# A change to a kernel

A Trainium2 kernel in Tile for eight cores. Each change is traced through the code before it is run; then its result is given, and at the end why.

## The inputs

From the reference program:

~~~python
kernel_name = 'mk_seq_preln_d2_jaxref_r4_ba83b3'
~~~

The reference program's inputs, by name, type and shape, before any split over the cores:

~~~text
L0_attn_x: bfloat16 [8, 512, 256]
L0_attn_Wq: bfloat16 [256, 256]
L0_attn_Aq: bfloat16 [256, 8]
L0_attn_Bq: bfloat16 [8, 256]
L0_attn_Wk: bfloat16 [256, 256]
L0_attn_Ak: bfloat16 [256, 8]
L0_attn_Bk: bfloat16 [8, 256]
L0_attn_Wv: bfloat16 [256, 256]
L0_attn_Av: bfloat16 [256, 8]
L0_attn_Bv: bfloat16 [8, 256]
L0_attn_Wp: bfloat16 [256, 256]
L0_ffn_gate_w: bfloat16 [8, 256]
L0_ffn_gate_bank: bfloat16 [8, 256, 512]
L0_ffn_up_bank: bfloat16 [8, 256, 512]
L0_ffn_down_bank: bfloat16 [8, 512, 256]
L1_attn_W_in: bfloat16 [3072, 256]
L1_attn_b_in: bfloat16 [3072]
L1_attn_W_out: bfloat16 [256, 1024]
L1_attn_b_out: bfloat16 [256]
L1_ffn_w_gate: bfloat16 [704, 256]
L1_ffn_w_up: bfloat16 [704, 256]
L1_ffn_w_down: bfloat16 [256, 704]
~~~

## The kernel

This version passes the check below.

~~~python
import numpy as np
from concourse import mybir
F32 = mybir.dt.float32
BF16 = mybir.dt.bfloat16
AF = mybir.ActivationFunctionType
ALU = mybir.AluOpType
AX = mybir.AxisListType
U16 = mybir.dt.uint16
T = 512
NT = 4
D = 256
GR = 128
Z_LO, Z_HI = 1e-25, 1e25
NE, NO = 8, 3
NSLOT = GR * (NE + NO)
ALL8 = ("core_a", "core_b", "hbm")
def input_shard_spec():
    return {
        "L0_attn_x": (ALL8, None, None),
        "L1_attn_W_in": (ALL8, None),
        "L1_attn_W_out": (None, ALL8),
        "L1_ffn_w_gate": (ALL8, None),
        "L1_ffn_w_up": (ALL8, None),
        "L1_ffn_w_down": (ALL8, None),
    }
def _bf16_split(v, n):
    import ml_dtypes
    parts, rest = [], np.asarray(v, np.float64)
    for _ in range(n):
        p = rest.astype(np.float32).astype(ml_dtypes.bfloat16)
        parts.append(p)
        rest = rest - p.astype(np.float64)
    return parts
def _consts():
    import ml_dtypes
    bf = ml_dtypes.bfloat16
    start = 2.0 ** (-(2.0 ** (-(np.log2(16) - 3))))
    slopes = np.array([start * start**i for i in range(16)])
    kaug = np.zeros((128, 4, T), bf)
    qaug = np.zeros((128, 1), np.float32)
    j = np.arange(T)
    for h in range(16):
        g, p = divmod(h, 4)
        parts = _bf16_split(-slopes[h] * j, 3)
        for r in range(3):
            kaug[32 * p + 16 + r, g, :] = parts[r]
    for p in range(4):
        qaug[32 * p + 16 : 32 * p + 19, 0] = 1.0
    f = np.arange(32, dtype=np.float32) / 31.0
    theta = (10000.0**f).astype(np.float32)
    pos = np.arange(T, dtype=np.float32)[None, :] / theta[:, None]
    cos = np.tile(np.cos(pos), (4, 1)).astype(bf)
    sn = np.sin(pos)
    sin = np.concatenate([sn, -sn, sn, -sn], 0).astype(bf)
    ident = np.eye(128).astype(bf)
    mask = (np.arange(128)[None, :] >= np.arange(128)[:, None]).astype(bf)
    tri = (np.arange(128)[None, :] > np.arange(128)[:, None]).astype(bf)
    identf = np.eye(128).astype(np.float32)
    mneg = np.where(np.arange(128)[None, :] > np.arange(128)[:, None], -1e30, 0.0).astype(bf)
    iota = np.tile(np.arange(GR * NE, dtype=np.uint16)[None, :], (128, 1))
    pidx = (np.arange(128)[:, None] + 128 * np.arange(NE)[None, :]).astype(np.float32)
    low = np.zeros((8, 8), np.float32)
    low[np.arange(8)[:, None] > np.arange(8)[None, :]] = 1.0
    sml = np.zeros((128, 88), np.float32)
    sml[:, 0:8] = np.arange(8, 0, -1)
    sml[:, 8:16] = GR * np.arange(8)
    sml[:, 16:80] = low.reshape(1, 64)
    sml[:, 80:88] = np.arange(8)
    cbf = np.concatenate([ident, mask, tri, mneg], 1)
    cs = np.concatenate([cos, sin], 1)
    cf = np.concatenate([qaug, pidx, sml, np.full((128, 4), -0.5, np.float32)], 1)
    return dict(cbf=cbf, cs=cs, cf=cf, identf=identf, iota=iota, kaug=kaug)
def kernel(tc, ins, outs):
    nc = tc.nc
    C = {k: nc.inline_tensor(v, name="cst_" + k) for k, v in _consts().items()}
    with tc.sbuf_pool(name="flags", bufs=1) as FP:
        rcs = FP.tile([128, 2, NT, 16], F32, name="rcs")
        flags = FP.tile([1, 8, 16], BF16, name="flags")
        bad = FP.tile([1, 1], F32, name="bad")
        badi = FP.tile([1, 1], mybir.dt.int32, name="badi")
        _body(tc, ins, outs[0], C, (rcs, flags, FP))
        nc.vector.tensor_reduce(out=bad[:], in_=flags[:].rearrange("p r f -> p (r f)"), axis=AX.X, op=ALU.max)
        nc.vector.tensor_copy(out=badi[:], in_=bad[:])
        rv = nc.values_load(badi[0:1, 0:1], min_val=0, max_val=1)
        with tc.If(rv > 0):
            _body(tc, ins, outs[0], C, None)
def _body(tc, ins, out, C, guard):
    import contextlib
    from concourse import bass
    nc = tc.nc
    with contextlib.ExitStack() as es:
        P1 = es.enter_context(tc.sbuf_pool(name="p1", bufs=1))
        W2 = es.enter_context(tc.sbuf_pool(name="w2", bufs=2))
        W4 = es.enter_context(tc.sbuf_pool(name="w4", bufs=5))
        PB = es.enter_context(tc.psum_pool(name="pb", bufs=2))
        PS = es.enter_context(tc.psum_pool(name="ps", bufs=1))
        p0cm = tc.sbuf_pool(name="p0", bufs=1)
        P0 = p0cm.__enter__()
        def big(dt=F32, n=1024):
            return PB.tile([128, n], dt, name="pbig", tag="pbig")
        flip = [0]
        def small(shape=(128, 512), dt=F32, tag="C"):
            if tag == "C":
                flip[0] ^= 1
                tag = "C%d" % flip[0]
            return PS.tile(list(shape), dt, name="ps" + tag, tag=tag)
        def cload(name, shape, dt, eng, pool=P1):
            t = pool.tile(shape, dt, name="c_" + name)
            eng.dma_start(out=t[:], in_=C[name][:])
            return t
        def sync_dep(a, b):
            tc.add_manual_dep(a.ins, b.ins.name, mybir.DependencyInfo(mybir.DependencyClass.Sync, mybir.DependencyReason.DATA), reason="order")
        warm = P0.tile([128, 1], F32, name="warm")
        nc.gpsimd.memset(warm[:], 1.0)
        nc.gpsimd.tensor_tensor(out=warm[:], in0=warm[:], in1=warm[:], op=ALU.pow)
        cbf = P1.tile([128, 4, 128], BF16, name="cbf")
        nc.scalar.dma_start(out=cbf[:].rearrange("p a b -> p (a b)"), in_=C["cbf"][:])
        ident, mask, tri, mneg = (cbf[:, i, :] for i in range(4))
        xb = P0.tile([128, NT, D], BF16, name="xb")
        nc.sync.dma_start(out=xb[:], in_=ins["L0_attn_x"][0].rearrange("(t p) d -> p t d", p=128))
        wnat = {n: P0.tile([128, 2, D], BF16, name="wnat" + n) for n in "qkv"}
        anat = P0.tile([128, 3, 2, 8], BF16, name="anat")
        bnat = P0.tile([8, 3, D], BF16, name="bnat")
        def ldw(n, eng):
            eng.dma_start(out=wnat[n][:], in_=ins["L0_attn_W" + n][:, :].rearrange("(c p) d -> p c d", p=128))
        def lda(n, eng):
            eng.dma_start(out=anat[:, "qkv".index(n)], in_=ins["L0_attn_A" + n][:, :].rearrange("(c p) r -> p c r", p=128))
            eng.dma_start(out=bnat[:, "qkv".index(n)], in_=ins["L0_attn_B" + n][:, :])
        ldw("q", nc.scalar)
        lda("q", nc.sync)
        lda("k", nc.sync)
        ldw("k", nc.sync)
        lda("v", nc.scalar)
        ldw("v", nc.scalar)
        cf = P1.tile([128, 101], F32, name="cf")
        nc.sync.dma_start(out=cf[:], in_=C["cf"][:])
        qaug, pidx, sml, mhalf = cf[:, 0:1], cf[:, 1:9], cf[:, 9:97], cf[:, 97:101]
        kaug = cload("kaug", [128, 4, T], BF16, nc.sync, P0)
        wp = P0.tile([128, 2, D], BF16, name="wp")
        nc.sync.dma_start(out=wp[:], in_=ins["L0_attn_Wp"][:, :].rearrange("(c p) d -> p c d", p=128))
        gw = P0.tile([8, D], BF16, name="gw")
        nc.sync.dma_start(out=gw[:], in_=ins["L0_ffn_gate_w"][:, :])
        win_s = P0.tile([128, 3, D], BF16, name="win_s")
        nc.sync.dma_start(out=win_s[:], in_=ins["L1_attn_W_in"][:, :].rearrange("(c p) d -> p c d", p=128))
        wo_s = P0.tile([128, 2, 128], BF16, name="wo_s")
        nc.sync.dma_start(out=wo_s[:], in_=ins["L1_attn_W_out"][:, :].rearrange("(c p) d -> p c d", p=128))
        NF = 512 + 704
        fw = P0.tile([88, NF], BF16, name="fw")
        bqk = P1.tile([24, 128], BF16, name="bqk")
        bo = P1.tile([1, D], BF16, name="bo")
        cs = P1.tile([128, 2 * T], BF16, name="cs")
        bT = P1.tile([128, 16], F32, name="bT")
        bvT = P1.tile([128, 8], BF16, name="bvT")
        crow = P1.tile([1, D], BF16, name="crow")
        cosT, sinT = cs[:, 0:T], cs[:, T : 2 * T]
        ones = P1.tile([128, 128], BF16, name="ones")
        nc.vector.memset(ones[:], 1.0)
        gball = P1.tile([128, 8, 2, 512], BF16, name="gball", tag="m0")
        uball = P1.tile([128, 8, 2, 512], BF16, name="uball", tag="m1")
        dball = P1.tile([128, 8, 4, D], BF16, name="dball", tag="m2")
        x = P1.tile([128, NT, D], F32, name="x")
        def ln_tile(t, tag):
            st = W2.tile([128, 6], F32, name="st", tag="st" + tag)
            mv = W2.tile([128, 2], F32, name="mv", tag="mv" + tag)
            nc.vector.bn_stats(out=st[:], in_=x[:, t, :])
            nc.vector.bn_aggr(out=mv[:], in_=st[:])
            rs = W2.tile([128, 1], F32, name="rs", tag="rs" + tag)
            nc.vector.tensor_scalar_add(rs[:], mv[:, 1:2], 1e-5)
            rstd = W2.tile([128, 1], F32, name="rstd", tag="rstd" + tag)
            nc.gpsimd.tensor_tensor(out=rstd[:], in0=rs[:], in1=mhalf[:, 0:1], op=ALU.pow)
            return mv, rstd
        def normalize(dst, t, tag, src=None):
            mv, rstd = ln_tile(t, tag)
            return nc.vector.tensor_scalar(out=dst, in0=x[:, t, :] if src is None else src, scalar1=mv[:, 0:1], scalar2=rstd[:, 0:1], op0=ALU.subtract, op1=ALU.mult)
        def transposed(dst, src, eng, tag="C"):
            pt = small((128, 2, 128), BF16, tag)
            for c in range(2):
                nc.tensor.transpose(pt[:, c, :], src[:, c * 128 : c * 128 + 128], ident)
            if eng is nc.scalar:
                return nc.scalar.copy(out=dst, in_=pt[:])
            return eng.tensor_copy(out=dst, in_=pt[:])
        wqk = {n: P0.tile([128, 2, 16, 32], BF16, name="wT" + n) for n in "qk"}
        for n in "qk":
            nc.gpsimd.memset(wqk[n][:], 0.0)
        wvT = P0.tile([128, 2, D], BF16, name="wTv")
        xn = P0.tile([128, NT, D], BF16, name="xn", tag="xn")
        xT0 = P0.tile([128, 2, T], BF16, name="xT", tag="xT")
        st = P0.tile([128, NT, 6], F32, name="st0")
        mv = P0.tile([128, NT, 2], F32, name="mv0")
        rs = P0.tile([128, NT], F32, name="rs0")
        rstd = P0.tile([128, NT], F32, name="rstd0")
        for t in range(NT):
            nc.vector.bn_stats(out=st[:, t, :], in_=xb[:, t, :])
        for t in range(NT):
            nc.vector.bn_aggr(out=mv[:, t, :], in_=st[:, t, :])
        nc.vector.tensor_scalar_add(rs[:], mv[:, :, 1], 1e-5)
        nc.gpsimd.tensor_tensor(out=rstd[:], in0=rs[:], in1=mhalf, op=ALU.pow)
        va = P0.tile([128, NT, 16, 17], BF16, name="va")
        nc.gpsimd.memset(va[:], 1.0)
        aT = P0.tile([8, 3, D], BF16, name="aT")
        pa = small((8, 3, D), BF16)
        for n in range(3):
            for c in range(2):
                nc.tensor.transpose(pa[:, n, c * 128 : (c + 1) * 128], anat[:, n, c, :], ident)
        nc.vector.tensor_scalar_mul(aT[:], pa[:], 2.0)
        for ni, n in enumerate("qkv"):
            pw = small((128, 2, D), tag="AB"[ni] if ni < 2 else "C")
            for kc in range(2):
                for oc in range(2):
                    nc.tensor.matmul(pw[:, kc, oc * 128 : oc * 128 + 128], lhsT=wnat[n][:, oc, kc * 128 : kc * 128 + 128], rhs=ident, start=kc + oc == 0, stop=False)
            for kc in range(2):
                nc.tensor.matmul(pw[:, kc, :], lhsT=bnat[:, ni, kc * 128 : kc * 128 + 128], rhs=aT[:, ni, :], start=False, stop=kc == 1)
            if n == "v":
                nc.scalar.copy(out=wvT[:], in_=pw[:])
            else:
                for kc in range(2):
                    (nc.scalar.copy if kc else nc.vector.tensor_copy)(out=wqk[n][:, kc, :, 0:16], in_=pw[:, kc, :].rearrange("p (h e) -> p h e", e=16))
        for t in range(NT):
            nc.vector.tensor_scalar(out=xn[:, t, :], in0=xb[:, t, :], scalar1=mv[:, t, 0:1], scalar2=rstd[:, t : t + 1], op0=ALU.subtract, op1=ALU.mult)
            last = transposed(xT0[:, :, t * 128 : t * 128 + 128], xn[:, t, :], nc.scalar if t % 2 else nc.vector)
        def rcp(layer, t, h, n):
            if guard is None:
                return W2.tile([128, n], F32, name="rc%d" % n)[:]
            return guard[0][:, layer, t, h : h + n]
        NPAIR = (4, 2, 1, 1)
        def attn_tile(t, score, score_nat, pv, scale, mask_eng):
            w = (t + 1) * 128
            if guard is None:
                for pr in range(8):
                    for i in range(2):
                        ps = big()
                        score_nat(ps[:, 0:w], i, pr)
                        nc.tensor.matmul(ps[:, t * 128 : w], lhsT=ident, rhs=mneg, start=False, stop=True)
                        nm = W2.tile([128, 1], F32, name="nm")
                        nc.vector.tensor_reduce(out=nm[:], in_=ps[:, 0:w], axis=AX.X, op=ALU.max)
                        nc.vector.tensor_scalar_mul(nm[:], nm[:], -scale)
                        pn = W4.tile([128, 2, 512], BF16, name="pn", tag="pt")
                        nc.scalar.activation(out=pn[:, 0, 0:w], in_=ps[:, 0:w], func=AF.Exp, scale=scale, bias=nm[:, 0:1])
                        pT = small((128, 4, 128), BF16)
                        for kb in range(t + 1):
                            nc.tensor.transpose(pT[:, kb, :], pn[:, 0, kb * 128 : kb * 128 + 128], ident)
                        nc.vector.tensor_copy(out=pn[:, 1, 0:w], in_=pT[:, 0 : t + 1, :].rearrange("p k q -> p (k q)"))
                        pv(pr, i, [(kb, pn[:, 1, kb * 128 : kb * 128 + 128]) for kb in range(t + 1)])
                return
            for u in range(8 // NPAIR[t]):
                prs = range(u * NPAIR[t], (u + 1) * NPAIR[t])
                ps = big()
                for pi, pr in enumerate(prs):
                    for kb in range(t + 1):
                        for i in range(2):
                            o = i * 512 + pi * w + kb * 128
                            pm = mask_eng is None and kb == t
                            if pm:
                                nc.tensor.matmul(ps[:, o : o + 128], lhsT=mneg, rhs=ident, start=True, stop=False)
                            score(ps[:, o : o + 128], i, pr, kb, not pm)
                pt = W4.tile([128, 2, 512], BF16, name="pt", tag="pt")
                tot = NPAIR[t] * w
                nc.scalar.activation(out=pt[:, :, 0:tot], in_=ps[:].rearrange("p (i n) -> p i n", i=2)[:, :, 0:tot], func=AF.Exp, scale=scale)
                if mask_eng is not None:
                    dg = pt[:, :, 0:tot].rearrange("p i (a n) -> p i a n", n=w)[:, :, :, t * 128 : w]
                    mb = mask.unsqueeze(1).unsqueeze(1).broadcast_to([128, 2, NPAIR[t], 128])
                    mask_eng.tensor_tensor(out=dg, in0=dg, in1=mb, op=ALU.mult)
                for pi, pr in enumerate(prs):
                    for i in range(2):
                        pv(pr, i, [(kb, pt[:, i, pi * w + kb * 128 : pi * w + kb * 128 + 128]) for kb in range(t + 1)])
        qT = P0.tile([128, 4, T], BF16, name="qT")
        kT = P0.tile([128, 4, T], BF16, name="kT")
        for g in range(4):
            pq = small()
            for kc in range(2):
                nc.tensor.matmul(pq[:], lhsT=wqk["q"][:, kc, 4 * g : 4 * g + 4, :].rearrange("p h e -> p (h e)"), rhs=xT0[:, kc, :], start=kc == 0, stop=kc == 1)
            nc.scalar.activation(out=qT[:, g, :], in_=pq[:], func=AF.Identity, bias=qaug[:, 0:1], scale=0.25)
            pk = small()
            for kc in range(2):
                nc.tensor.matmul(pk[:], lhsT=wqk["k"][:, kc, 4 * g : 4 * g + 4, :].rearrange("p h e -> p (h e)"), rhs=xT0[:, kc, :], start=kc == 0, stop=kc == 1)
            nc.vector.tensor_tensor(out=kT[:, g, :], in0=pk[:], in1=kaug[:, g, :], op=ALU.add)
        for t in range(NT):
            pv_ = small((128, D))
            for kc in range(2):
                nc.tensor.matmul(pv_[:], lhsT=xT0[:, kc, t * 128 : t * 128 + 128], rhs=wvT[:, kc, :], start=kc == 0, stop=kc == 1)
            nc.vector.tensor_copy(out=va[:, t, :, 0:16], in_=pv_[:].rearrange("p (h e) -> p h e", e=16))
        wpT = P0.tile([128, 2, D], BF16, name="wpT")
        pp = small((128, 2, D), BF16)
        for g in range(2):
            for c in range(2):
                nc.tensor.transpose(pp[:, g, c * 128 : c * 128 + 128], wp[:, c, g * 128 : g * 128 + 128], ident)
        nc.scalar.copy(out=wpT[:], in_=pp[:])
        gwT = P1.tile([128, 2, 8], BF16, name="gwT")
        pg = small((128, 2, 8), BF16)
        for c in range(2):
            nc.tensor.transpose(pg[:, c, :], gw[:, c * 128 : c * 128 + 128], ident[0:8, 0:8])
        nc.vector.tensor_copy(out=gwT[:], in_=pg[:])
        nc.gpsimd.tensor_copy(out=x[:], in_=xb[:])
        nc.gpsimd.memset(fw[:, 512:1216], 1.0)
        def after(i_):
            sync_dep(i_, last)
        identf = P0.tile([128, 128], F32, name="identf")
        iota = P0.tile([128, GR * NE], U16, name="iota")
        after(nc.sync.dma_start(out=identf[:], in_=C["identf"][:]))
        after(nc.sync.dma_start(out=iota[:], in_=C["iota"][:]))
        for e in range(0, 8, 2):
            for d_, nm in ((gball, "gate"), (uball, "up"), (dball, "down")):
                after(nc.sync.dma_start(out=d_[:, e : e + 2], in_=ins["L0_ffn_%s_bank" % nm][e : e + 2].rearrange("e (c p) h -> p e c h", p=128)))
        after(nc.sync.dma_start(out=fw[:, 0:256], in_=ins["L1_ffn_w_gate"][:, :]))
        after(nc.sync.dma_start(out=fw[:, 256:512], in_=ins["L1_ffn_w_up"][:, :]))
        after(nc.sync.dma_start(out=fw[0:32, 512:1216], in_=ins["L1_ffn_w_down"][:, :]))
        after(nc.sync.dma_start(out=cs[:], in_=C["cs"][:]))
        after(nc.sync.dma_start(out=bqk[:], in_=ins["L1_attn_b_in"][:].rearrange("(c p) -> c p", p=128)))
        after(nc.sync.dma_start(out=bo[:], in_=ins["L1_attn_b_out"][:].unsqueeze(0)))
        pay_a = [P0.tile([128, 384], BF16, name="pay_a%d" % kc) for kc in range(2)]
        pay_o = P0.tile([128, D], BF16, name="pay_o")
        pay_g = P0.tile([128, 2, 2, 88], BF16, name="pay_g")
        pay_d = P0.tile([88, 8, 32], BF16, name="pay_d")
        ev_a = [P1.tile([128, 8, 384], BF16, name="ev_a%d" % kc) for kc in range(2)]
        ev_o = P1.tile([128, 8, D], BF16, name="ev_o")
        ev_g = P1.tile([128, 8, 2, 2, 88], BF16, name="ev_g")
        ev_d = P1.tile([88, 8, 8, 32], BF16, name="ev_d")
        def quant(dst, src, parts, ncol, pool, tag, meng, segs, gate):
            nb = ncol // 16
            blk = lambda a: a.rearrange("p (b e) -> p b e", e=16)
            sc = pool.tile([parts, nb], F32, name="qsc", tag=tag + "sc")
            sync_dep(nc.vector.tensor_reduce(out=sc[:], in_=blk(src), axis=AX.X, op=ALU.max, apply_absolute_value=True), gate)
            nc.vector.tensor_scalar(out=sc[:], in0=sc[:], scalar1=1.0 / 6.0, scalar2=1e-12, op0=ALU.mult, op1=ALU.max)
            ri = pool.tile([parts, nb], F32, name="qri", tag=tag + "ri")
            nc.vector.reciprocal(ri[:], sc[:])
            nc.vector.tensor_scalar(out=ri[:], in0=ri[:], scalar1=1.0 - 2.0**-22, scalar2=None, op0=ALU.mult)
            xs = pool.tile([parts, ncol], F32, name="qx", tag=tag + "x")
            meng.tensor_tensor(out=blk(xs[:]), in0=blk(src), in1=ri[:].unsqueeze(2).broadcast_to([parts, nb, 16]), op=ALU.mult)
            cc = pool.tile([parts, ncol], F32, name="qc", tag=tag + "c")
            nc.scalar.activation(out=cc[:], in_=xs[:], func=AF.Abs, scale=float(2**22))
            xr = pool.tile([parts, ncol], F32, name="qr", tag=tag + "r")
            nc.vector.scalar_tensor_tensor(out=xr[:], in0=cc[:], scalar=float(2**22), in1=xs[:], op0=ALU.max, op1=ALU.add)
            nc.vector.scalar_tensor_tensor(out=xs[:], in0=cc[:], scalar=float(2**22), in1=xr[:], op0=ALU.max, op1=ALU.subtract, reverse1=True)
            b0 = 0
            for n_ in segs:
                sb_ = slice(b0, b0 + n_)
                meng.tensor_tensor(out=dst[:, b0 * 16 : b0 * 16 + n_ * 16].rearrange("p (e b) -> p b e", b=n_), in0=blk(xs[:])[:, sb_], in1=sc[:, sb_].unsqueeze(2).broadcast_to([parts, n_, 16]), op=ALU.mult)
                b0 += n_
        def fquant(dst, src, nb, tag, meng):
            n = nb * 16
            eb = lambda a: a.rearrange("p (e b) -> p e b", b=nb)
            bc = lambda a: a.unsqueeze(1).broadcast_to([128, 16, nb])
            am = F3.tile([128, nb], F32, name="am", tag=tag + "am")
            nc.vector.tensor_reduce(out=am[:], in_=src.rearrange("p (e b) -> p b e", b=nb), axis=AX.X, op=ALU.max, apply_absolute_value=True)
            sc = F3.tile([128, nb], BF16, name="sc", tag=tag + "sc")
            nc.vector.tensor_scalar(out=sc[:], in0=am[:], scalar1=1.0 / 6.0, scalar2=1e-12, op0=ALU.mult, op1=ALU.max)
            ri = F3.tile([128, nb], BF16, name="ri", tag=tag + "ri")
            with nc.allow_low_precision("block scales in bf16"):
                nc.vector.reciprocal(ri[:], sc[:])
            xs = F3.tile([128, n], BF16, name="xs", tag=tag + "xs")
            meng.tensor_tensor(out=eb(xs[:]), in0=eb(src), in1=bc(ri[:]), op=ALU.mult)
            cu = F3.tile([128, n], U16, name="cu", tag=tag + "cu")
            nc.vector.tensor_scalar(out=cu[:], in0=xs[:].bitcast(U16), scalar1=0x7F80, scalar2=0x0040, op0=ALU.bitwise_and, op1=ALU.bitwise_or)
            nc.vector.tensor_scalar(out=cu[:], in0=cu[:], scalar1=float(0x3FC0), scalar2=float(0x300), op0=ALU.max, op1=ALU.add)
            cb_ = cu[:].bitcast(BF16)
            nc.vector.tensor_tensor(out=xs[:], in0=xs[:], in1=cb_, op=ALU.add)
            nc.vector.tensor_tensor(out=xs[:], in0=xs[:], in1=cb_, op=ALU.subtract)
            meng.tensor_tensor(out=eb(dst), in0=eb(xs[:]), in1=bc(sc[:]), op=ALU.mult)
        def prep_attn_weights():
            for kc in range(2):
                pw = small((128, 384), BF16, "B")
                for c in range(3):
                    nc.tensor.transpose(pw[:, c * 128 : c * 128 + 128], win_s[:, c, kc * 128 : kc * 128 + 128], ident)
                nc.vector.tensor_copy(out=pay_a[kc][:], in_=pw[:])
            pw = small((128, D), BF16, "B")
            for c in range(2):
                nc.tensor.transpose(pw[:, c * 128 : c * 128 + 128], wo_s[:, c, :], ident)
            nc.vector.tensor_copy(out=pay_o[:], in_=pw[:])
            with tc.collective(replica_groups=[list(range(8))], shared_outs=[ev_a[0][:], ev_a[1][:], ev_o[:]], sems=1) as cc:
                (recv,) = cc.sems
                for dst, src in ((ev_a[0][:], pay_a[0][:]), (ev_a[1][:], pay_a[1][:]), (ev_o[:], pay_o[:])):
                    cc.remote_dma_broadcast_einops(dst, src, remote_sem=recv, repeat="R p f -> S p R f")
                cc.wait_inc(recv, 48, acquire=[ev_a[0][:], ev_a[1][:], ev_o[:]])
        def prep_ffn_weights(routed):
            fq = P0.tile([88, NF], BF16, name="fq")
            quant(fq[:], fw[:], 88, NF, P0, "wq", nc.gpsimd, (16, 16, 44), routed)
            pw = small((128, 4, 88), BF16, "B")
            for m in range(2):
                for kc in range(2):
                    nc.tensor.transpose(pw[:, 2 * m + kc, :], fq[:, m * 256 + kc * 128 : m * 256 + kc * 128 + 128], ident[0:88, 0:88])
            nc.vector.tensor_copy(out=pay_g[:].rearrange("p m c f -> p (m c) f"), in_=pw[:])
            pw = small((88, 8, 32), BF16, "B")
            for c in range(8):
                nc.tensor.transpose(pw[:, c, :], fq[0:32, 512 + c * 88 : 512 + c * 88 + 88], ident[0:32, 0:32])
            nc.vector.tensor_copy(out=pay_d[:], in_=pw[:])
            with tc.collective(replica_groups=[list(range(8))], shared_outs=[ev_g[:], ev_d[:]], sems=1) as cc:
                (recv,) = cc.sems
                fl = lambda t, s: t[:].rearrange(s)
                cc.remote_dma_broadcast_einops(fl(ev_g, "p r m c f -> p r (m c f)"), fl(pay_g, "p m c f -> p (m c f)"), remote_sem=recv, repeat="R p f -> S p R f")
                cc.remote_dma_broadcast_einops(fl(ev_d, "p r m c -> p r (m c)"), fl(pay_d, "p m c -> p (m c)"), remote_sem=recv, repeat="R p f -> S p R f")
                cc.wait_inc(recv, 32, acquire=[ev_g[:], ev_d[:]])
        xT1 = P0.tile([128, 2, T], BF16, name="xT1", tag="xT1")
        xn1 = P0.tile([128, NT, D], BF16, name="xn1", tag="xn1")
        pl = P0.tile([128, NT, 8], F32, name="lg")
        ots = []
        for t in range(NT):
            po = small((128, 16, 17), tag="A")
            def score(ap, i, pr, kb, first, t=t):
                g, p = pr % 4, 32 * (2 * (pr // 4) + i)
                nc.tensor.matmul(ap, lhsT=kT[p : p + 32, g, kb * 128 : kb * 128 + 128], rhs=qT[p : p + 32, g, t * 128 : t * 128 + 128], start=True, stop=True)
            def score_nat(ap, i, pr, t=t):
                g, p = pr % 4, 32 * (2 * (pr // 4) + i)
                nc.tensor.matmul(ap, lhsT=qT[p : p + 32, g, t * 128 : t * 128 + 128], rhs=kT[p : p + 32, g, 0 : (t + 1) * 128], start=True, stop=False)
            def pv(pr, i, blocks, po=po):
                h = 4 * (pr % 4) + 2 * (pr // 4) + i
                for kb, b in blocks:
                    nc.tensor.matmul(po[:, h, :], lhsT=b, rhs=va[:, kb, h, :], start=kb == 0, stop=kb == len(blocks) - 1)
            attn_tile(t, score, score_nat, pv, 1.0, nc.vector)
            rc = rcp(0, t, 0, 16)
            nc.vector.reciprocal(rc, po[:, :, 16])
            ot = W4.tile([128, D], BF16, name="ot", tag="ot0")
            ots.append(ot)
            nc.vector.tensor_tensor(out=ot[:].rearrange("p (h e) -> p h e", e=16), in0=po[:, :, 0:16], in1=rc.unsqueeze(2).broadcast_to([128, 16, 16]), op=ALU.mult)
        for t in range(NT):
            ot = ots[t]
            oT = W2.tile([128, 2, 128], BF16, name="oT")
            transposed(oT[:], ot[:], nc.vector)
            py = small((128, D))
            for c in range(2):
                nc.tensor.matmul(py[:], lhsT=oT[:, c, :], rhs=wpT[:, c, :], start=c == 0, stop=c == 1)
            nc.vector.tensor_tensor(out=x[:, t, :], in0=x[:, t, :], in1=py[:], op=ALU.add)
            normalize(xn1[:, t, :], t, "b")
            transposed(xT1[:, :, t * 128 : t * 128 + 128], xn1[:, t, :], nc.vector)
            pg = small((128, 8))
            for kc in range(2):
                nc.tensor.matmul(pg[:], lhsT=xT1[:, kc, t * 128 : t * 128 + 128], rhs=gwT[:, kc, :], start=kc == 0, stop=kc == 1)
            nc.vector.tensor_copy(out=pl[:, t, :], in_=pg[:])
        prep_attn_weights()
        b48 = lambda a: a.unsqueeze(2).broadcast_to([128, NT, 8])
        mx = P1.tile([128, NT], F32, name="mx")
        wt = P1.tile([128, NT, 8], F32, name="wt")
        oh = P1.tile([128, NT, 8], BF16, name="oh")
        nc.vector.tensor_reduce(out=mx[:], in_=pl[:], axis=AX.X, op=ALU.max)
        nc.vector.tensor_tensor(out=wt[:], in0=pl[:], in1=b48(mx[:]), op=ALU.is_ge)
        nc.vector.tensor_tensor(out=wt[:], in0=wt[:], in1=sml[:, 0:8].unsqueeze(1).broadcast_to([128, NT, 8]), op=ALU.mult)
        nc.vector.tensor_reduce(out=mx[:], in_=wt[:], axis=AX.X, op=ALU.max)
        nc.vector.tensor_tensor(out=oh[:], in0=wt[:], in1=b48(mx[:]), op=ALU.is_equal)
        pr_ = small((128, NT, 8))
        for t in range(NT):
            for j in range(t + 1):
                nc.tensor.matmul(pr_[:, t, :], lhsT=(tri if j == t else ones[:]), rhs=oh[:, j, :], start=j == 0, stop=j == t)
        pc = small((128, 8))
        for j in range(NT):
            nc.tensor.matmul(pc[:], lhsT=ones[:], rhs=oh[:, j, :], start=j == 0, stop=j == NT - 1)
        bt8 = lambda a: a.unsqueeze(1).broadcast_to([128, NT, 8])
        gm = P0.tile([128, NT, NSLOT], BF16, name="gm")
        xg = P0.tile([128, 2, NSLOT], BF16, name="xg")
        gt = P0.tile([128, NE + NO, T], BF16, name="gt")
        y = P0.tile([128, NE + NO, D], BF16, name="y")
        def select(sv):
            nc.vector.tensor_tensor(out=sv[:], in0=sv[:], in1=oh[:], op=ALU.mult)
            slot = P0.tile([128, NT], F32, name="slot%d" % len(slots))
            nc.vector.tensor_reduce(out=slot[:], in_=sv[:], axis=AX.X, op=ALU.add)
            slots.append(slot)
            return slot
        def gather(slot, i0, s0, n):
            for t in range(NT):
                last_ = nc.vector.tensor_scalar(out=gm[:, t, s0 : s0 + n], in0=iota[:, i0 : i0 + n], scalar1=slot[:, t : t + 1], scalar2=None, op0=ALU.is_equal)
            for kc in range(2):
                pgt = small((128, n))
                for t in range(NT):
                    nc.tensor.matmul(pgt[:], lhsT=xn1[:, t, kc * 128 : kc * 128 + 128], rhs=gm[:, t, s0 : s0 + n], start=t == 0, stop=t == NT - 1)
                nc.scalar.copy(out=xg[:, kc, s0 : s0 + n], in_=pgt[:])
            return last_
        def slot_rows(slot, i):
            psl = small()
            for t in range(NT):
                nc.tensor.matmul(psl[:, t * 128 : t * 128 + 128], lhsT=slot[:, t : t + 1].broadcast_to([128, 128]), rhs=identf[:], start=True, stop=True)
            srow = P0.tile([128, T], U16, name="srow%d" % i)
            nc.scalar.copy(out=srow[:], in_=psl[:])
            return srow
        slots = []
        sv = P0.tile([128, NT, 8], F32, name="sv")
        over = P0.tile([128, NT, 8], F32, name="over")
        nc.vector.tensor_scalar(out=over[:], in0=pr_[:], scalar1=float(GR), scalar2=4096.0, op0=ALU.is_ge, op1=ALU.mult)
        nc.vector.tensor_tensor(out=sv[:], in0=pr_[:], in1=bt8(sml[:, 8:16]), op=ALU.add)
        nc.vector.tensor_tensor(out=sv[:], in0=sv[:], in1=over[:], op=ALU.add)
        slot1 = select(sv)
        gather(slot1, 0, 0, 512)
        ntl = P0.tile([128, 8], F32, name="ntl")
        nc.vector.tensor_scalar(out=ntl[:], in0=pc[:], scalar1=1.0 / GR, scalar2=(GR - 1.0) / GR - 0.5 + 0.5 / GR, op0=ALU.mult, op1=ALU.add)
        rank = P0.tile([128, NT, 8], F32, name="rank")
        nc.vector.tensor_copy(out=rank[:], in_=pr_[:])
        routed = gather(slot1, 512, 512, 512)
        nc.vector.tensor_scalar(out=ntl[:], in0=ntl[:], scalar1=float(2**23), scalar2=-float(2**23), op0=ALU.add, op1=ALU.add)
        nc.vector.tensor_scalar(out=ntl[:], in0=ntl[:], scalar1=-1.0, scalar2=0.0, op0=ALU.add, op1=ALU.max)
        pre = P0.tile([128, 8, 8], F32, name="pre")
        nc.vector.tensor_tensor(out=pre[:], in0=ntl[:].unsqueeze(1).broadcast_to([128, 8, 8]), in1=sml[:, 16:80].rearrange("p (a b) -> p a b", a=8), op=ALU.mult)
        st8 = P0.tile([128, 8], F32, name="st8")
        nc.vector.tensor_reduce(out=st8[:], in_=pre[:], axis=AX.X, op=ALU.add)
        inc = P0.tile([1, 8], F32, name="inc")
        nc.vector.tensor_tensor(out=inc[:], in0=st8[0:1, :], in1=ntl[0:1, :], op=ALU.add)
        cmp_ = P0.tile([1, NO, 8], F32, name="cmp")
        nc.vector.tensor_tensor(out=cmp_[:], in0=inc[:].unsqueeze(1).broadcast_to([1, NO, 8]), in1=sml[0:1, 80 : 80 + NO].unsqueeze(2).broadcast_to([1, NO, 8]), op=ALU.is_le)
        eid = P0.tile([1, NO], F32, name="eid")
        nc.vector.tensor_reduce(out=eid[:], in_=cmp_[:], axis=AX.X, op=ALU.add)
        eidi = P0.tile([1, NO], mybir.dt.int32, name="eidi")
        nc.vector.tensor_scalar(out=eidi[:], in0=eid[:], scalar1=7.0, scalar2=1024.0, op0=ALU.min, op1=ALU.mult)
        nc.vector.tensor_scalar(out=st8[:], in0=st8[:], scalar1=float(GR), scalar2=float(-GR), op0=ALU.mult, op1=ALU.add)
        nc.vector.tensor_scalar(out=over[:], in0=over[:], scalar1=-1.0, scalar2=4096.0, op0=ALU.mult, op1=ALU.add)
        nc.vector.tensor_tensor(out=rank[:], in0=rank[:], in1=over[:], op=ALU.add)
        nc.vector.tensor_tensor(out=rank[:], in0=rank[:], in1=bt8(st8[:]), op=ALU.add)
        slot2 = select(rank)
        gather(slot2, 0, GR * NE, GR * NO)
        srow1 = slot_rows(slot1, 1)
        srow2 = slot_rows(slot2, 2)
        gbf = gball[:].rearrange("p e c h -> p (e c h)")
        ubf = uball[:].rearrange("p e c h -> p (e c h)")
        dbf = dball[:].rearrange("p e c h -> p (e c h)")
        pX = [small((128, 2, D)) for _ in range(2)]
        if flip[0]:
            pX.reverse()
        def scatter(j):
            for t in range(NT):
                nc.tensor.matmul(pX[t // 2][:, t % 2, :], lhsT=gt[:, j, t * 128 : t * 128 + 128], rhs=y[:, j, :], start=j == 0 and t % 2 == 0, stop=j == NE + NO - 1 and t % 2 == 1)
        for j in range(NE + NO):
            pa = big()
            if j < NE:
                for hc in range(4):
                    for m, wb in ((0, gball), (1, uball)):
                        o = m * 512 + hc * 128
                        for kc in range(2):
                            nc.tensor.matmul(pa[:, o : o + 128], lhsT=wb[:, j, kc, hc * 128 : hc * 128 + 128], rhs=xg[:, kc, j * GR : j * GR + GR], start=kc == 0, stop=kc == 1)
            else:
                off = nc.tensor.value_load(eidi[0:1, j - NE : j - NE + 1], min_val=0, max_val=7 * 1024)
                for m, wb in ((0, gbf), (1, ubf)):
                    for kc in range(2):
                        nc.tensor.matmul(pa[:, m * 512 : m * 512 + 512], lhsT=xg[:, kc, j * GR : j * GR + GR], rhs=wb[:, bass.ds(off + kc * 512, 512)], start=kc == 0, stop=kc == 1)
            sl = W2.tile([128, 512], BF16, name="sl")
            nc.scalar.activation(out=sl[:], in_=pa[:, 0:512], func=AF.Silu)
            hT = W2.tile([128, 4, 128], BF16, name="hT")
            hg = hT if j < NE else W2.tile([128, 4, 128], BF16, name="hg")
            nc.vector.tensor_tensor(out=hg[:].rearrange("p c s -> p (c s)"), in0=sl[:], in1=pa[:, 512:1024], op=ALU.mult)
            if j >= NE:
                ph = small((128, 4, 128), BF16, "B")
                for c in range(4):
                    nc.tensor.transpose(ph[:, c, :], hg[:, c, :], ident)
                nc.vector.tensor_copy(out=hT[:], in_=ph[:])
            nc.vector.tensor_scalar(out=gt[:, j, :], in0=(srow1 if j < NE else srow2)[:], scalar1=pidx[:, j % NE : j % NE + 1], scalar2=None, op0=ALU.is_equal)
            py = small((128, D), tag="AB"[j % 2] if j < NE else "A")
            for c in range(4):
                nc.tensor.matmul(py[:], lhsT=hT[:, c, :], rhs=dball[:, j, c, :] if j < NE else dbf[:, bass.ds(off + c * 256, 256)], start=c == 0, stop=c == 3)
            nc.scalar.copy(out=y[:, j, :], in_=py[:])
            if j >= 1:
                scatter(j - 1)
            if j == 7:
                prep_ffn_weights(routed)
        scatter(NE + NO - 1)
        for t in range(NT):
            nc.vector.tensor_tensor(out=x[:, t, :], in0=x[:, t, :], in1=pX[t // 2][:, t % 2, :], op=ALU.add)
        pb_ = small((128, 24), BF16, "B")
        nc.tensor.transpose(pb_[:], bqk[:], ident[0:24, 0:24])
        nc.vector.tensor_copy(out=bT[:], in_=pb_[:, 0:16])
        nc.vector.tensor_copy(out=bvT[:], in_=pb_[:, 16:24])
        pcr = small((1, D), tag="B")
        for c in range(8):
            nc.tensor.matmul(pcr[:], lhsT=bvT[:, c : c + 1], rhs=ev_o[:, c, :], start=c == 0, stop=c == 7)
        nc.vector.tensor_tensor(out=crow[:], in0=pcr[:], in1=bo[:], op=ALU.add)
        p0cm.__exit__(None, None, None)
        L1 = es.enter_context(tc.sbuf_pool(name="l1", bufs=1, reuse_waits="tile"))
        L4 = es.enter_context(tc.sbuf_pool(name="l4", bufs=4, reuse_waits="tile"))
        L2 = es.enter_context(tc.sbuf_pool(name="l2", bufs=2, reuse_waits="tile"))
        F3 = es.enter_context(tc.sbuf_pool(name="f3", bufs=3, reuse_waits="tile"))
        evf = [ev_a[kc][:].rearrange("p r f -> p (r f)") for kc in range(2)]
        qk = P1.tile([128, 16, T], BF16, name="qk", tag="m0")
        sw = P1.tile([128, 16, T], BF16, name="sw", tag="m1")
        rk = P1.tile([128, 8, T], BF16, name="rk", tag="m2")
        rq = L1.tile([128, 2, 8, T], BF16, name="rq")
        vt = L1.tile([128, NT, 16, 65], BF16, name="vt")
        nc.scalar.copy(out=vt[:, :, :, 64:65].rearrange("p t h o -> p (t h o)"), in_=ones[:, 0:64])
        ob = L1.tile([128, NT, D], BF16, name="ob")
        xT2 = L1.tile([128, 2, T], BF16, name="xT2")
        st = L1.tile([128, NT, 6], F32, name="st2")
        mv = L1.tile([128, NT, 2], F32, name="mv2")
        rs = L1.tile([128, NT], F32, name="rs2")
        rstd = L1.tile([128, NT], F32, name="rstd2")
        xn2 = L1.tile([128, NT, D], BF16, name="xn2")
        for t in range(NT):
            nc.vector.bn_stats(out=st[:, t, :], in_=x[:, t, :])
        for t in range(NT):
            nc.vector.bn_aggr(out=mv[:, t, :], in_=st[:, t, :])
        nc.vector.tensor_scalar_add(rs[:], mv[:, :, 1], 1e-5)
        nc.gpsimd.tensor_tensor(out=rstd[:], in0=rs[:], in1=mhalf, op=ALU.pow)
        for t in range(NT):
            nc.vector.tensor_scalar(out=xn2[:, t, :], in0=x[:, t, :], scalar1=mv[:, t, 0:1], scalar2=rstd[:, t : t + 1], op0=ALU.subtract, op1=ALU.mult)
            transposed(xT2[:, :, t * 128 : t * 128 + 128], xn2[:, t, :], nc.scalar)
        for i in range(2):
            nc.gpsimd.memset(rq[64 * (1 - i) : 64 * (1 - i) + 64, i], 0.0)
        tags = ["B", "C0", "C1"]
        n_ = 0
        adds = []
        def rope_add():
            g, t1 = adds.pop(0)
            for i in range(2):
                hp = slice(64 * i, 64 * i + 64)
                nc.vector.tensor_tensor(out=rq[hp, i, 2 * g : 2 * g + 2], in0=t1[hp, 0:2], in1=sw[hp, 4 * g : 4 * g + 2], op=ALU.add)
            nc.gpsimd.tensor_tensor(out=rk[:, 2 * g : 2 * g + 2], in0=t1[:, 2:4], in1=sw[:, 4 * g + 2 : 4 * g + 4], op=ALU.add)
        for g in range(4):
            for s_, cc_ in enumerate((2 * g, 2 * g + 1, 8 + 2 * g, 9 + 2 * g)):
                pq = PS.tile([128, T], F32, name="pq", tag=tags[n_ % 3])
                n_ += 1
                for kc in range(2):
                    nc.tensor.matmul(pq[:], lhsT=evf[kc][:, cc_ * 128 : cc_ * 128 + 128], rhs=xT2[:, kc, :], start=kc == 0, stop=kc == 1)
                nc.scalar.activation(out=qk[:, 4 * g + s_, :], in_=pq[:], func=AF.Identity, bias=bT[:, cc_ : cc_ + 1])
            gs = slice(4 * g, 4 * g + 4)
            t1 = L2.tile([128, 4, T], BF16, name="t1")
            t2 = L2.tile([128, 4, T], BF16, name="t2")
            cb = cosT.unsqueeze(1).broadcast_to([128, 4, T])
            sb = sinT.unsqueeze(1).broadcast_to([128, 4, T])
            nc.vector.tensor_tensor(out=t2[:], in0=qk[:, gs], in1=cb, op=ALU.mult)
            nc.vector.tensor_tensor(out=t1[:], in0=qk[:, gs], in1=sb, op=ALU.mult)
            for blk in range(4):
                src = (blk ^ 1) * 32
                nc.sync.dma_start(out=sw[blk * 32 : blk * 32 + 32, gs], in_=t2[src : src + 32])
            adds.append((g, t1))
            if g:
                rope_add()
        rope_add()
        for t in range(NT):
            for hf in range(2):
                pv_ = PS.tile([128, T], F32, name="pv_", tag=tags[n_ % 3])
                n_ += 1
                for kc in range(2):
                    nc.tensor.matmul(pv_[:], lhsT=xT2[:, kc, t * 128 : t * 128 + 128], rhs=evf[kc][:, 2048 + hf * 512 : 2048 + hf * 512 + 512], start=kc == 0, stop=kc == 1)
                nc.scalar.copy(out=vt[:, t, hf * 8 : hf * 8 + 8, 0:64], in_=pv_[:].rearrange("p (h e) -> p h e", e=64))
        def attend(t):
            ot = L4.tile([128, 1024], BF16, name="ot1")
            cur = {}
            def score(ap, i, pr, kb, first):
                nc.tensor.matmul(ap, lhsT=rk[:, pr, kb * 128 : kb * 128 + 128], rhs=rq[:, i, pr, t * 128 : t * 128 + 128], start=first, stop=True)
            def score_nat(ap, i, pr):
                nc.tensor.matmul(ap, lhsT=rq[:, i, pr, t * 128 : t * 128 + 128], rhs=rk[:, pr, 0 : (t + 1) * 128], start=True, stop=False)
            def pv(pr, i, blocks):
                h = 2 * pr + i
                if h % 4 == 0:
                    cur["po"] = small((128, 4, 65), tag="A")
                po = cur["po"]
                for kb, b in blocks:
                    nc.tensor.matmul(po[:, h % 4, :], lhsT=b, rhs=vt[:, kb, h, :], start=kb == 0, stop=kb == len(blocks) - 1)
                if h % 4 == 3:
                    rc = rcp(1, t, h - 3, 4)
                    nc.vector.reciprocal(rc, po[:, :, 64])
                    nc.vector.tensor_tensor(out=ot[:, (h - 3) * 64 : (h + 1) * 64].rearrange("p (h e) -> p h e", e=64), in0=po[:, :, 0:64], in1=rc.unsqueeze(2).broadcast_to([128, 4, 64]), op=ALU.mult)
            attn_tile(t, score, score_nat, pv, 0.125, None)
            return ot
        def ffn(t, ot):
            X = ("C0", "C1", "C0", "A")[t]
            late = t >= 2
            def evac(dst, src):
                nc.scalar.copy(out=dst, in_=src)
            pt = small((128, 8, 128), BF16, X)
            for c in range(8):
                nc.tensor.transpose(pt[:, c, :], ot[:, c * 128 : c * 128 + 128], ident)
            oT = F3.tile([128, 8, 128], BF16, name="oT1")
            evac(oT[:], pt[:])
            if t == 3:
                silu_w = F3.tile([128, 1], BF16, name="siluw")
                sync_dep(nc.scalar.activation(out=silu_w[:], in_=oT[:, 0, 0:1], func=AF.Silu), lastt[0])
            py = small((128, D), tag=X)
            for c in range(8):
                nc.tensor.matmul(py[:], lhsT=oT[:, c, :], rhs=ev_o[:, c, :], start=c == 0, stop=False)
            nc.tensor.matmul(py[:], lhsT=ones[0:1, :], rhs=crow[:], start=False, stop=True)
            nc.vector.tensor_tensor(out=x[:, t, :], in0=x[:, t, :], in1=py[:], op=ALU.add)
            xn3 = F3.tile([128, D], BF16, name="xnf")
            normalize(xn3[:].rearrange("p (e b) -> p b e", b=16), t, "d", x[:, t, :].rearrange("p (b e) -> p b e", e=16))
            xq = F3.tile([128, D], BF16, name="xq")
            fquant(xq[:], xn3[:], 16, "fx", nc.vector)
            xqT = F3.tile([128, 2, 128], BF16, name="xqT")
            transposed(xqT[:], xq[:], nc.scalar if late else nc.vector, X)
            h = F3.tile([128, 704], BF16, name="h")
            if late:
                up = F3.tile([128, 704], BF16, name="up")
            for hf in range(4):
                tag = X if hf % 2 == 0 else "B"
                pa = big() if t == 3 and hf % 2 else small((128, 512), tag=tag)
                for m in range(2):
                    for kc in range(2):
                        nc.tensor.matmul(pa[:, m * 176 : m * 176 + 176], lhsT=xqT[:, kc, :], rhs=ev_g[:, hf * 2 : hf * 2 + 2, m, kc, :], start=kc == 0, stop=kc == 1)
                be = lambda a: a.rearrange("p (b e) -> p b e", e=16)
                hv = h[:].rearrange("p (e b) -> p b e", b=44)[:, hf * 11 : hf * 11 + 11, :]
                if late:
                    nc.scalar.activation(out=hv, in_=be(pa[:, 0:176]), func=AF.Silu)
                    nc.scalar.copy(out=up[:].rearrange("p (e b) -> p b e", b=44)[:, hf * 11 : hf * 11 + 11, :], in_=be(pa[:, 176:352]))
                else:
                    sg = F3.tile([128, 176], F32, name="sg")
                    lastt[0] = nc.scalar.activation(out=sg[:], in_=pa[:, 0:176], func=AF.Tanh, scale=0.5)
                    nc.vector.scalar_tensor_tensor(out=sg[:], in0=sg[:], scalar=1.0, in1=pa[:, 0:176], op0=ALU.add, op1=ALU.mult)
                    nc.vector.scalar_tensor_tensor(out=hv, in0=be(sg[:]), scalar=0.5, in1=be(pa[:, 176:352]), op0=ALU.mult, op1=ALU.mult)
            if late:
                nc.vector.tensor_tensor(out=h[:], in0=h[:], in1=up[:], op=ALU.mult)
            hq = F3.tile([128, 704], BF16, name="hq")
            fquant(hq[:], h[:], 44, "fh", nc.vector if late else nc.gpsimd)
            pt = small((88, 8, 128), BF16, X)
            for c in range(8):
                nc.tensor.transpose(pt[:, c, :], hq[:, c * 88 : c * 88 + 88], ident)
            hqT = F3.tile([88, 8, 128], BF16, name="hqT")
            evac(hqT[:], pt[:])
            py = small((128, D), tag=X)
            for c in range(8):
                nc.tensor.matmul(py[:], lhsT=hqT[:, c, :], rhs=ev_d[:, :, c, :], start=c == 0, stop=c == 7)
            nc.vector.tensor_tensor(out=ob[:, t, :], in0=x[:, t, :], in1=py[:], op=ALU.add)
        lastt = [None]
        ots = [attend(0), attend(1)]
        ffn(0, ots[0])
        ots.append(attend(2))
        ffn(1, ots[1])
        ots.append(attend(3))
        if guard is not None:
            rcs, flags, FP = guard
            rf = rcs[:].rearrange("p l t h -> p (l t h)")
            lo = FP.tile([128, 128], F32, name="lo")
            nc.vector.tensor_scalar(out=lo[:], in0=rf, scalar1=Z_LO, scalar2=None, op0=ALU.is_ge)
            nc.vector.scalar_tensor_tensor(out=lo[:], in0=rf, scalar=Z_HI, in1=lo[:], op0=ALU.is_le, op1=ALU.mult)
            okr = FP.tile([128, 1], F32, name="okr")
            nc.vector.tensor_reduce(out=okr[:], in_=lo[:], axis=AX.X, op=ALU.min)
            okb = FP.tile([128, 1], BF16, name="okb")
            nc.vector.tensor_copy(out=okb[:], in_=okr[:])
            pk_ = big()[0:1, 0:16]
            nc.tensor.matmul(pk_, lhsT=okb[:], rhs=ones[:, 0:16], start=True, stop=True)
            mybad = FP.tile([1, 16], BF16, name="mybad")
            nc.vector.tensor_scalar(out=mybad[:], in0=pk_, scalar1=127.5, scalar2=None, op0=ALU.is_lt)
        ffn(2, ots[2])
        ffn(3, ots[3])
        every = P1.tile([128, NT, 8, D], BF16, name="every", tag="m1")
        shared = [every[:]]
        if guard is not None:
            shared.append(guard[1][:])
        with tc.collective(replica_groups=[list(range(8))], shared_outs=shared, sems=NT + 1) as cc:
            for t in range(NT):
                cc.remote_dma_broadcast_einops(every[:, t], ob[:, t, :], remote_sem=cc.sems[t], repeat="R p f -> S p R f")
                cc.wait_inc(cc.sems[t], 16, acquire=[every[:, t]])
                trig = cc.last_trigger
                if t == 0 and guard is not None:
                    n_ = cc.remote_dma_broadcast_einops(flags[:], mybad[:], remote_sem=cc.sems[NT], repeat="R p f -> S p R f")
                    cc.wait_inc(cc.sems[NT], n_, acquire=[flags[:]])
        for t in range(NT):
            st_ = (nc.sync if t % 2 else nc.scalar).dma_start(out=out[:, t * 128 : t * 128 + 128, :].rearrange("r p d -> p r d"), in_=every[:, t])
            if t == 2:
                sync_dep(st_, trig)
~~~

## The check

Each version is built for the chip and then run in the instruction-level simulator with its race detector on. The run must end, and the outputs must be finite and agree with the reference within bounds. A version can fail by a data race, a semaphore race, a deadlock, NaN or inf, wrong values, a read of memory that it has not written, or a refusal by the build. The simulator fills memory that was never written with NaN and refuses most reads of bytes that still belong to an earlier tile. Tile gives a tile its slot at its first write; tiles of one tag take their slots in the order in which the code first writes them, while other ready work may be reordered; a deadlock over slots is found when the kernel is built.

## Change 1, to the kernel above

~~~diff
--- before.py
+++ after.py
@@ -633,7 +633,7 @@
             def pv(pr, i, blocks):
                 h = 2 * pr + i
                 if h % 4 == 0:
-                    cur["po"] = small((128, 4, 65), tag="A")
+                    cur["po"] = small((128, 4, 65), tag=("A", "C1")[h // 4 % 2])
                 po = cur["po"]
                 for kb, b in blocks:
                     nc.tensor.matmul(po[:, h % 4, :], lhsT=b, rhs=vt[:, kb, h, :], start=kb == 0, stop=kb == len(blocks) - 1)
@@ -644,7 +644,7 @@
             attn_tile(t, score, score_nat, pv, 0.125, None)
             return ot
         def ffn(t, ot):
-            X = ("C0", "C1", "C0", "A")[t]
+            X = ("C0", "B", "C0", "A")[t]
             late = t >= 2
             def evac(dst, src):
                 nc.scalar.copy(out=dst, in_=src)
@@ -671,8 +671,8 @@
             if late:
                 up = F3.tile([128, 704], BF16, name="up")
             for hf in range(4):
-                tag = X if hf % 2 == 0 else "B"
-                pa = big() if t == 3 and hf % 2 else small((128, 512), tag=tag)
+                odd = hf % 2 and late
+                pa = big() if odd and t == 3 else small((128, 512), tag="B" if odd else X)
                 for m in range(2):
                     for kc in range(2):
                         nc.tensor.matmul(pa[:, m * 176 : m * 176 + 176], lhsT=xqT[:, kc, :], rhs=ev_g[:, hf * 2 : hf * 2 + 2, m, kc, :], start=kc == 0, stop=kc == 1)
~~~

### Trace

1. Hunks, in order.
   - `pv` in `attend`: the layer-1 accumulator `cur["po"]` moves from tag "A" alone to "A" for h=0..3 and 8..11, and "C1" for h=4..7 and 12..15. Shape stays [128,4,65] F32.
   - `ffn`: X for t=1 becomes "B" instead of "C1".
   - `hf` loop: odd halves go to "B" or `big()` only when `late`. For t<2, all four halves take X.

2. PSUM space. `PB` has bufs=2 tiles of 1024 F32, 4 KiB each, so 4 banks. `PS` has bufs=1 with tags A, B, C0 and C1, one bank each. That totals 8 banks, all that the Trainium skill gives a partition. `po` is 260 F32 = 1040 bytes, within one bank. No new tag appears, so the space is unchanged.

3. Third hunk. For t=0, `odd` is False and then False again (`late` is False), so pa uses C0 four times. For t=1 it uses B four times. For t=2, hf=0 gives `0`, tag C0; hf=1 gives True, and `odd and t == 3` is False, so tag B. For t=3, X="A" and odd halves use `big()`. Halves for t=2 and t=3 are as before. For t<2 each of these C0 or B tiles is consumed by tanh and the two `scalar_tensor_tensor` reads before the next tile of that tag is needed. The chain closes.

4. ffn(1) on B: the tiles pt, py, the `transposed` tile, four pa, pt and py form one serial chain, each evacuated without needing a later B tile. ffn(2) uses B for its odd halves after ffn(1) in code order. Nothing in ffn(1) waits on ffn(2). Closed.

5. First hunk, guarded body. Does anything between a `po` first write and its last read want A or C1? In the fast branch, `attn_tile` takes `ps = big()` and `pt` from W4, then calls `pv`. No "C" tile is taken inside. For t=2, NPAIR=1: pr=2 gives h=4 (first write of the C1 tile) and h=5, pr=3 gives h=6 and 7, then `nc.vector.reciprocal(rc, po[:, :, 64])` and the multiply release it. For t=0, NPAIR=4: pr=0..3 covers h=0..7, A then C1, still in order. Before attend, `pv_` tiles on C1 are copied by ScalarE. ffn(0) holds C0, ffn(1) holds B. ffn(3) uses A after attend(3). This body closes.

6. Second body. `with tc.If(rv > 0): _body(tc, ins, outs[0], C, None)` is traced at build whatever the flag is at run time. There `guard is None`, so `attn_tile` takes its first branch: for each pr and i it does `pT = small((128, 4, 128), BF16)`, with default tag "C". `flip[0] ^= 1` makes this alternate C0 and C1 on every call.

7. Does a C1 `pT` fall inside the life of a C1 `po`? attend for t=0, h by h:
   - h=0..3: po on A; the pT tiles on C0 and C1 are each copied out to `pn[:, 1]`. No conflict.
   - h=4: pT on some C tag, transposed, copied, released. Then `pv` takes `po` with tag ("A","C1")[1] = "C1", first written by the matmul into `po[:, 0, :]`.
   - h=5, 6, 7: three alternating pT tiles, so at least one is on C1, at h=5 or h=6, whichever parity `flip` holds.

   `po` is read by the reciprocal only at `h % 4 == 3`, that is h=7, after the matmul into `po[:, 3, :]`.

8. The cycle: that C1 `pT` is first written by `nc.tensor.transpose(pT[:, kb, :], ...)`, which needs the only C1 slot. The slot returns when `po` is released, after the reciprocal and the multiply at h=7. Those need pv for h=5, 6 and 7, whose `lhsT` is `pn[:, 1, ...]`, written by `nc.vector.tensor_copy(out=pn[:, 1, 0:w], in_=pT...)`. So pT waits for po and po waits for pT.

9. Can reordering escape it? Tiles of one tag are first written in code order, so the C1 pT comes after po. Writing po later at h=4 does not help, since the pT still stands behind it. bufs=1 leaves no second slot. The earlier form kept po on A, which pT never takes; the layer-0 `po` still does, so layer 0 is unaffected. The same cycle recurs at h=12..15 and for every t.

10. Weighing: the guarded path traces clean, with ordered slot reuse and no bank shared by two live tiles. The fallback body contains a slot cycle independent of schedule and data, met while the kernel is being built, before any value is computed. The forecast is a deadlock over the C1 slot, found at build.

Verdict before the run: it deadlocks (chance of passing: 3 in 100).

### Result

The version deadlocked.

~~~text
concourse.bass_interp.DeadlockException: Deadlock detected!
Tile psC1_4854 (needed by I-4855, InstMatmult from kernel.py::241) is waiting for a slot of tag 'C1' of pool 'ps' (bufs=1); all of that tag's slots are held by psC1_4832.
Tile pn_4916 (needed by I-4917, InstActivation from kernel.py::238) is waiting for a slot of tag 'pt' of pool 'w4' (bufs=5); all of that tag's slots are held by pn_4852, pn_4864, pn_4879, pn_4892, pn_4904.
Tile pbig_4938 (needed by I-4939, InstMatmult from kernel.py::632) is waiting for a slot of tag 'pbig' (without tag= or offset=, a tile's tag is its name) of pool 'pb' (bufs=2); all of that tag's slots are held by pbig_4910, pbig_4925.
If the tiles on a line above must be live at the same time, raise bufs= for their tag or give some of them another tag.
Core 0, ins I-4856, InstTensorCopy from kernel.py::242 deadlocked waiting for instruction I-4855, InstMatmult from kernel.py::241 to complete in instruction I-4856
Core 0, ins I-4857, InstMatmult from kernel.py::639 deadlocked waiting for instruction I-4856, InstTensorCopy from kernel.py::242 to complete in instruction I-4857
Core 0, ins I-4869, InstMatmult from kernel.py::639 deadlocked waiting for instruction I-4857, InstMatmult from kernel.py::639 to start in instruction I-4869
Core 0, ins I-4871, InstReciprocal from kernel.py::642 deadlocked waiting for instruction I-4857, InstMatmult from kernel.py::639 to complete in instruction I-4871
Core 0, ins I-4871, InstReciprocal from kernel.py::642 deadlocked waiting for instruction I-4869, InstMatmult from kernel.py::639 to complete in instruction I-4871
Core 0, ins I-4872, InstTensorTensor from kernel.py::643 deadlocked waiting for instruction I-4871, InstReciprocal from kernel.py::642 to complete in instruction I-4872
Core 0, ins I-4872, InstTensorTensor from kernel.py::643 deadlocked waiting for instruction I-4857, InstMatmult from kernel.py::639 to complete in instruction I-4872
[cut]
~~~

## Trying a fix

Step 8 found it. psC1_4855's transpose is I-4855, for tile psC1_4854; the slot's holder psC1_4832 is the layer-1 `po`, freed only after I-4871 and I-4872. Tag "B" for `pT` frees both `po` tags in the fallback and keeps the whole change. The message is cut.

~~~diff
--- before.py
+++ after.py
@@ -237,5 +237,5 @@
                         pn = W4.tile([128, 2, 512], BF16, name="pn", tag="pt")
                         nc.scalar.activation(out=pn[:, 0, 0:w], in_=ps[:, 0:w], func=AF.Exp, scale=scale, bias=nm[:, 0:1])
-                        pT = small((128, 4, 128), BF16)
+                        pT = small((128, 4, 128), BF16, "B")
                         for kb in range(t + 1):
                             nc.tensor.transpose(pT[:, kb, :], pn[:, 0, kb * 128 : kb * 128 + 128], ident)
~~~

`pT` now stands apart from both `po` tags in either layer, and each is freed by its own copy. The new risk is sharing B with ffn(1) and the odd halves of ffn(2), but their tiles lie wholly between or after the attends and need no later `pT`. At 1 KiB it fits a bank. The 64 skipped toggles of layer 0 leave the parity of `flip` for pX as before, so a hidden second fault seems unlikely. Chance of passing: 93 in 100.

The patched version passed the check.

The name psC1_4855 in the try is wrong: the message has no such tile, and I-4855 is the transpose into psC1_4854. The patched version built and passed, so the slot cycle is gone. The patch cures the fault and keeps all three hunks. It gives up the alternation of `pT` over C0 and C1 in the fallback, layer 0 included, where the next transposes could overlap the previous copy. The result does not show that the fallback arm ran, no hunk was tested alone, and the patched version was not run on a chip.

## Why change 1 failed

A tag with bufs=1 gives its one slot to the next tile only after the last reader of the tile that holds it, in every body that is built. The rule comes from the message and the code. Before the change the layer-1 `po` stayed on "A", which the fallback's `pT` never asked for, so `pT` could alternate over C0 and C1 within its span.

On a chip. The build stops while the instructions are being ordered, so no program exists and nothing reaches a chip.

The trace in hindsight. Steps 6 to 8 decided it, and they hold. Step 7 left the parity of `flip` open. The message has one pending `pv` matmul between the one that follows the blocked copy and the reciprocal, which likely puts the blocked `pT` at h=6; either parity deadlocks. Step 9 foresaw that reordering would not help, and the result agrees. Steps 3 to 5, on `ffn` and the guarded body, agree with the pass of the patched version, which keeps those hunks. The recurrence at h=12..15 and at every t was not run.

To carry over. When an accumulator that lives across several heads moves to another single-slot PSUM tag, list every tile taken between its first write and its last read in each branch that is built, the fallback included, and count a default tag that alternates as both of its tags.
